# A change to a kernel

A Trainium2 kernel in raw Bass. Each change is traced through the code before it is run; then its result is given, and at the end why.

## The inputs

From the reference program:

~~~python
kernel_name = 'mk_gnn_resnorm_d4_gnn_r8_6271f7'
~~~

The reference program's inputs, by name, type and shape:

~~~text
x: float32 [6250, 64]
src: int32 [200000]
dst: int32 [200000]
edge_attr_16: float32 [200000, 16]
edge_attr_32: float32 [200000, 32]
edge_weight: float32 [200000]
L0_gnn_W_edge: float32 [2, 64, 16]
L0_gnn_b_edge: float32 [2, 64]
L0_gnn_W_pre: float32 [2, 64, 192]
L0_gnn_b_pre: float32 [2, 64]
L0_gnn_W_post: float32 [2, 64, 1024]
L0_gnn_b_post: float32 [2, 64]
L0_gnn_W_lin: float32 [2, 64, 64]
L0_gnn_b_lin: float32 [2, 64]
L0_gnn_bn_gamma: float32 [2, 64]
L0_gnn_bn_beta: float32 [2, 64]
L3_gnn_mW1: float32 [160, 128]
L3_gnn_mb1: float32 [128]
L3_gnn_mW2: float32 [128, 64]
L3_gnn_mb2: float32 [64]
L3_gnn_uW1: float32 [128, 128]
L3_gnn_ub1: float32 [128]
L3_gnn_uW2: float32 [128, 64]
L3_gnn_ub2: float32 [64]
~~~

## The kernel

This version passes the check below. Parts that the changes do not touch are left out, as marked.

~~~python
import numpy as np
import concourse.bass as bass
from concourse import mybir
from contextlib import ExitStack
N, E, F, FE16, FE32, HID = 6250, 200000, 64, 16, 32, 128
P = 128
NB = -(-N // P)
NP = NB * P
TG = 16
GE = TG * P
NI = -(-E // (2 * GE))
NG = 2 * NI
EP = NG * GE
NT = EP // P
SUB = 4
SE = GE // SUB
ST = TG // SUB
D4 = 4
NGR = NP // D4
GB = P // D4
AW = NB * D4
STEPS = 2 * NG * TG
SG = TG
SC = -(-STEPS // P)
SPARE = TG
BLK = GB * AW
BIG = 1.7e38
AVG = float(np.log(17.0))
EPS = 1e-5
CB = 7
NC4 = -(-NB // 4)
KINDS = ["pna", "pna", "mlp"]
NPASS = len(KINDS)
W_OF = {"pna": 4 * F, "mlp": HID}
assert NT + NGR <= STEPS + 1
def before(per_pass):
    out = [0]
# ... lines 38 to 44 stand in the diff
MIDS = {"pna": 4, "mlp": 1}
# ... lines 46 to 56 stand in the diff
SQRTS = [("log",)] + [(n, l, c) for l in (0, 1) for n, m in (("agg", NB // CB), ("bn", 1)) for c in range(m)] \
    + [("ln", 0), ("norm",), ("ln", 1), ("ln", 2), ("ln", 3)]
ORD = {s: n + 1 for n, s in enumerate(SQRTS)}
def build(nc, inp, out):
    f32, bf16, i32 = mybir.dt.float32, mybir.dt.bfloat16, mybir.dt.int32
    ALU, ACT, AX = mybir.AluOpType, mybir.ActivationFunctionType, mybir.AxisListType.X
    ctx = ExitStack()
    with ctx:
        def sb(name, shape, dt=f32):
            return ctx.enter_context(nc.sbuf_tensor(name, shape, dt))
# ... lines 67 to 73 stand in the diff
        same_d = nc.dram_tensor("same_d", (SC * P + 1,), f32).ap()
        dest_d = nc.dram_tensor("dest_d", (SC * P,), i32).ap()
        group_d = nc.dram_tensor("group_d", ((NGR + SPARE) * P, AW), f32).ap()
        scan_d = {k: nc.dram_tensor(f"scan_{k}", (EP, w), f32).ap() for k, w in W_OF.items()}
        scan_store = {k: v.rearrange("(g p t) w -> g p (t w)", p=P, t=TG) for k, v in scan_d.items()}
        arena = sb("arena", [P, NB * 4 * F])
        ident = sb("ident", [P, P])
        lim_buf = sb("lim_buf", [P, 2 * SE])
        ones = sb("ones", [P, P])
        down = lim_buf[:, 0:P]
        corner = lim_buf[:, P:2 * P]
        sgn = sb("sgn", [P, 1])
        nid = sb("nid", [P, NB])
        valid = sb("valid", [P, NB])
        cnt = sb("cnt", [P, NB])
        nz = sb("nz", [P, NB])
# ... lines 90 to 93 left out
        eidx = sb("eidx", [P, NB], i32)
        cur = sb("cur", [P, NB, F])
        acc = sb("acc", [P, NB, F])
        tmp = sb("tmp", [P, NB, F])
        adst = sb("adst", [P, NB, F])
        xt = sb("xt", [F, NP])
# ... lines 100 to 106 stand in the diff
        same = sb("same", [P, 2, SG])
        attr = sb("attr", [FE32, 2, GE])
        gat = sb("gat", [P, 2 * GE])
        mid = sb("mid", [P, 4 * SE])
        dest = sb("dest", [1, 2, SG], i32)
        stage = sb("stage", [P, 2, 4, AW])
# ... lines 113 to 119 stand in the diff
        igrp = ints[0:NB, 288:288 + GB]
        lim = lim_buf[:, :].rearrange("p (r n) -> p r n", r=2)
        qm = mid[:, 0:4 * SE].rearrange("p (r k n) -> p r k n", r=2, k=2)
        proj = [sb(f"proj{l}", [F, 2 * F]) for l in range(2)]
        projb = [sb(f"projb{l}", [1, 2 * F]) for l in range(2)]
# ... lines 125 to 130 left out
        p3 = sb("p3", [F, 2 * HID])
        p3b = sb("p3b", [1, 2 * HID])
        w1c = sb("w1c", [FE32, HID])
        w2 = sb("w2", [HID, F])
        u1a = sb("u1a", [F, HID])
        u1b = sb("u1b", [F, HID])
        ub1 = sb("ub1", [HID, 1])
        u2 = sb("u2", [HID, F])
        ps = ctx.enter_context(nc.psum_tensor("ps", [P, 8, 512], f32))
        rows_out = {k: arena[:, 0:2 * TG * w].rearrange("p (q n) -> p q n", q=2) for k, w in W_OF.items()}
        scan = arena[:, 8192:12288].rearrange("p (k n) -> p k n", k=2)
        ugat = arena[:, 4096:8192].rearrange("p (q t f) -> p q t f", q=2, f=HID)
        gat_m = gat[:, :].rearrange("p (q t f) -> p q t f", q=2, f=HID)
# ... lines 144 to 149 stand in the diff
        ends = {k: arena[:, 0:NB * w].rearrange("p (b w) -> p b w", w=w) for k, w in W_OF.items()}
        agg = gat[:, 0:CB * 5 * F].rearrange("p (b c) -> p b c", c=5 * F)
        aggt = gat[:, CB * 5 * F:CB * 5 * F + 6 * P].rearrange("p (r k n) -> p r k n", r=2, k=3)
        vu = arena[:, 0:NB * 2 * HID].rearrange("p (b w) -> p b w", w=2 * HID)
        used = [0]
        def carve(rows, *free):
            n = int(np.prod(free))
            part = mid[0:rows, used[0]:used[0] + n]
            used[0] += n
            return part.rearrange("p (k n) -> p k n", k=free[0]) if len(free) > 1 else part
        dcur = arena[:, 0:NT].bitcast(i32)
        dprev = arena[:, NT:2 * NT].bitcast(i32)
        keep0 = keep[:, 0, 0:NT]
        lasti = arena[:, 2 * NT:3 * NT].bitcast(i32)
        lastf = arena[:, 3 * NT:4 * NT]
        lcmp = arena[:, 4 * NT:5 * NT]
        drow = arena[:, 0:NP].rearrange("p (b n) -> p b n", n=P).bitcast(i32)
        dcmp = arena[:, NP:2 * NP].rearrange("p (b n) -> p b n", n=P)
        tcount = st1
        tidx = carve(P, NB).bitcast(i32)
        pdst = arena[:, 0:SC * P].rearrange("p (c n) -> p c n", n=P)
        psrc = arena[:, SC * P:2 * SC * P].rearrange("p (c n) -> p c n", n=P)
        pw = arena[:, 2 * SC * P:3 * SC * P].rearrange("p (c n) -> p c n", n=P)
        in_group = tmp[:, 0:NB // 2 * 2, :].rearrange("p (b r) f -> p b (r f)", r=2)
        pblk = gat[:, 0:SC * P].rearrange("p (c n) -> p c n", n=P)
        slotf = arena[:, 0:NGR]
        scmp = arena[:, NGR:2 * NGR]
        slots = arena[:, 2 * NGR:3 * NGR].bitcast(i32)
# ... lines 178 to 215 left out
        ld = [sem(f"group_loaded{q}") for q in range(2)]
        gt = [[sem(f"gathered{q}_{s}") for s in range(SUB)] for q in range(2)]
# ... lines 218 to 229 left out
        same_ok = sem("same_group_made")
        same_st = sem("same_group_stored")
        hot = sem("one_hots_made")
        bld = sem("pair_products")
        acd = sem("pair_rows_added")
# ... lines 235 to 241 stand in the diff
        lnp = sem("block_product")
        ltc = sem("block_product_kept")
        lbt = sem("block_product_turned")
        go_pe = sem("block_turns_begun")
        lnc = sem("block_rows_copied")
        lxr = sem("propagation_input_ready")
        zt = sem("turned")
        md = sem("mid_ready")
        scn = sem("scanned")
# ... lines 251 to 255 left out
        staged = sem("indices_staged")
        go = sem("group_gathers_begun")
        go_sp = sem("group_fetches_begun")
# ... lines 259 to 264 left out
        tab = sem("table_stored")
# ... lines 266 to 288 left out
        def reach(eng, s, base, rel):
            if isinstance(rel, int):
                rel = max(rel, 0)
                if base + rel == 0:
                    return
            eng.wait_ge(s, rel + base)
# ... lines 295 to 315 left out
        def _(sp):
            sp.dma_start(dcur, inp["dst_pad"][1:1 + EP].rearrange("(p n) -> p n", p=P)).then_inc(ld_d, 16)
            sp.dma_start(dprev, inp["dst_pad"][0:EP].rearrange("(p n) -> p n", p=P)).then_inc(ld_d, 16)
            sp.dma_start(lasti, inp["dst_last"].partition_broadcast(P)).then_inc(ld_d, 16)
            def w(dst, src):
                wl.append(1)
                sp.dma_start(dst, src).then_inc(ld_w, 16)
# ... lines 323 to 347 left out
            sp.dma_start(keep_d.rearrange("g n -> (g n)").rearrange("(p n) -> p n", p=P), keep0).then_inc(keep_st, 16)
# ... lines 349 to 352 left out
            sp.dma_start(slots[:, :], ends_d.partition_broadcast(P)).then_inc(slot_ld, 16)
# ... lines 354 to 366 left out
            def store_pairs(k, g, s, q):
                n = SUB * g + s
                reach(sp, acd, PR0[k], 4 * (n + 1))
                sp.sem_inc(go_sp, 1)
                for m in range(4):
                    v = sp.value_load(dest[0:1, q, 4 * s + m:4 * s + m + 1], min_val=0, max_val=(NGR + SPARE - 1) * P)
                    sp.dma_start(group_d[bass.ds(v, P), :], stage[:, s % 2, m, :]).then_inc(ast[s % 2], 16)
            for k, kind in enumerate(KINDS):
                if k == 2:
# ... lines 376 to 385 stand in the diff
                                         group_d[0:NGR * P, :].rearrange("(n g p) w -> n p g w", g=GB, p=P)[
                                             b, :, :, :]).then_inc(ablk_ld[(r + j) % 2], 16)
                        blocks(sp, load_block)
# ... lines 389 to 401 stand in the diff
                        if kind == "pna":
                            sp.dma_start(attr[0:FE16, q, :], inp["a16_g"][g, :, :]).then_inc(ld[q], 16)
                            at = bass.ds(PR0[k] + g * SG, SG)
                            sp.dma_start(step_in[:, q, :, :], step_d[:, :, at]).then_inc(ld[q], 16)
                            sp.dma_start(same[:, q, :], same_d[at].partition_broadcast(P)).then_inc(ld[q], 16)
                            sp.dma_start(dest[:, q, :], dest_d[at].rearrange("(a n) -> a n", a=1)).then_inc(ld[q], 16)
# ... lines 408 to 415 stand in the diff
                        store_pairs(k, NG - 1, s, 1)
                if k == 1:
                    sp.wait_ge(bns, 3)
                    sp.dma_start(adst[:, :, :], inp["x"].rearrange("(b p) f -> p b f", p=P)).then_inc(xin, 16)
            sp.wait_ge(fin, 1)
            full = N // P
            sp.dma_start(out[0:full * P, :].rearrange("(b p) f -> p b f", p=P), acc[:, 0:full, :]).then_inc(outs, 16)
            sp.dma_start(out[full * P:N, :], acc[0:N - full * P, full, :]).then_inc(outs, 16)
            sp.wait_ge(outs, 32)
        @block.gpsimd
        def _(pool):
            pool.memset(ident[:, :], 0.0).then_inc(made, 1)
            pool.memset(ones[:, :], 1.0).then_inc(made, 1)
            pool.memset(lim_buf[:, 0:2 * P], 0.0).then_inc(made, 1)
# ... lines 430 to 435 left out
            pool.affine_select(out=ident[:, :], in_=ident[:, :], compare_op=ALU.not_equal, fill=1.0,
# ... lines 437 to 442 left out
            for b in range(NB):
                pool.indirect_dma_start(drow[:, b, :], None, inp["dst_tiles"],
                                        bass.IndirectOffsetOnAxis(ap=tidx[:, b:b + 1], axis=0)).then_inc(drow_ok, 16)
            pool.wait_ge(pair_ok, 1)
            for c in range(SC):
                for dst, src in ((pdst.bitcast(i32), "dst_tiles"), (psrc.bitcast(i32), "src_tiles"), (pw, "w_tiles")):
                    pool.indirect_dma_start(dst[:, c, :], None, inp[src], bass.IndirectOffsetOnAxis(
# ... lines 450 to 478 stand in the diff
                for b in range(NB):
                    pool.indirect_dma_start(ends[kind][:, b, :], None, scan_d[kind], bass.IndirectOffsetOnAxis(
                        ap=eidx[:, b:b + 1], axis=0)).then_inc(er, 16)
        @block.vector
        def _(dve):
            chain = [0]
            def link(ins):
                chain[0] += 1
                ins.then_inc(dch, 1)
                dve.wait_ge(dch, chain[0])
            dve.wait_ge(ld_d, 48)
            dve.tensor_tensor(keep0, dcur, dprev, ALU.is_equal).then_inc(keep_ok, 1)
# ... lines 491 to 497 left out
            link(dve.memset(p3b[:, 0:HID], 0.0))
            dve.wait_ge(made, 11)
            link(dve.tensor_copy(nid[:, :], inid))
            dve.tensor_copy(sid[:, :], isid)
            dve.tensor_copy(iota_c[:, :], icol)
            dve.tensor_copy(spare[:, :], isp)
            link(dve.tensor_copy(endg[:, :], igrp))
            link(dve.memset(stage[:, :, :, :], 0.0))
            link(dve.tensor_scalar(valid[:, :], nid[:, :], float(N), None, ALU.is_lt))
# ... lines 507 to 531 left out
            dve.tensor_scalar(st2[:, :], st1[:, :], 1.0, None, ALU.add).then_inc(rq, 1)
# ... lines 533 to 551 left out
            dve.tensor_tensor(gsm[:, :], gs[:, :], ps[:, 5, 0:SC], ALU.is_equal).then_inc(same_in, 1)
# ... lines 553 to 559 left out
            dve.tensor_scalar(desti[:, :], destf[:, :], float(P), None, ALU.mult).then_inc(dest_ok, 1)
# ... lines 561 to 586 left out
            dve.tensor_copy(psrc, psrc.bitcast(i32)).then_inc(pkey_ok, 1)
            def layer_norm(n, src, res):
                link(dve.reduce_sum(st1[:, :], src[:, :, :], AX))
                link(dve.tensor_scalar(st1[:, :], st1[:, :], 1.0 / F, None, ALU.mult))
                link(dve.tensor_tensor(src[:, :, :], src[:, :, :], bcast(st1[:, :], F), ALU.subtract))
                link(dve.tensor_tensor(tmp[:, :, :], src[:, :, :], src[:, :, :], ALU.mult))
                link(dve.reduce_sum(st2[:, :], tmp[:, :, :], AX))
                dve.tensor_scalar(st2[:, :], st2[:, :], 1.0 / F, EPS, ALU.mult, ALU.add).then_inc(rq, 1)
                dve.wait_ge(rs, ORD["ln", n])
                link(dve.reciprocal(st2[:, :], st2[:, :]))
                link(dve.tensor_tensor(res[:, :, :], src[:, :, :], bcast(st2[:, :], F), ALU.mult))
            def projection(k):
                for j in range(PJN[k]):
                    dve.wait_ge(pjp, PJ0[k] + j + 1)
                    if k == 2:
                        n = min(2, NB - 2 * j)
                        dve.tensor_copy(vu[:, 2 * j:2 * j + n, :], ps[:, 4 + j % 4, 0:n * 2 * HID].rearrange(
                            "p (b w) -> p b w", b=n)).then_inc(pjs, 1)
                    else:
                        n = min(4, NB - 4 * j)
                        v = ps[:, 4 + j % 4, 0:n * 2 * F].rearrange("p (b w) -> p b w", b=n)
                        dve.tensor_copy(tmp[:, 4 * j:4 * j + n, :], v[:, :, 0:F])
                        dve.tensor_copy(adst[:, 4 * j:4 * j + n, :], v[:, :, F:2 * F]).then_inc(pjs, 1)
                dve.wait_ge(pjs, PJ0[k] + PJN[k])
                dve.memset(st2[:, 0:1], 0.0).then_inc(tbr, 1)
            def one_hots(q, s):
                cols = step_in[:, q, :, 4 * s:4 * s + 4]
                dve.tensor_tensor(hot_l[:, s % 2, :, :], iota_c[:, 0:P].unsqueeze(1).broadcast_to([P, 4, P]),
                                  bcast(cols[:, 1, :], P), ALU.is_equal).then_inc(hot, 1)
# ... lines 616 to 621 stand in the diff
                        g = 2 * i + q
# ... lines 623 to 631 stand in the diff
                            reach(dve, scn, SC0[k], SCANS[kind] * n)
                            here = slice(s * SE, (s + 1) * SE)
                            last = (s * SE - 1) % GE
                            dve.tensor_tensor_scan(scan[:, 0, here], keep[:, q, here], data,
                                                   scan[:, 0, last:last + 1], ALU.mult, ALU.add).then_inc(scn, 1)
                            if kind == "pna":
                                dve.tensor_tensor_scan(scan[:, 1, here], lim[:, s % 2, :], qm[:, s % 2, 1, :],
                                                       scan[:, 1, last:last + 1], ALU.min, ALU.max).then_inc(scn, 1)
                                reach(dve, bld, ONE0[k], n + 1)
                                reach(dve, ast[s % 2], 128 * NG * k, 64 * (2 * g + s // 2))
                                for m in range(4):
                                    reach(dve, acd, PR0[k], 4 * n + m)
                                    last_row = stage[:, s % 2, m - 1, :] if m else stage[:, 1 - s % 2, 3, :]
                                    dve.scalar_tensor_tensor(
                                        out=stage[:, s % 2, m, :], in0=last_row,
                                        scalar=same[:, q, 4 * s + m:4 * s + m + 1],
                                        in1=ps[:, 2 + m // 2, (m % 2) * AW:(m % 2 + 1) * AW],
                                        op0=ALU.mult, op1=ALU.add).then_inc(acd, 1)
                turns(dve, body)
                dve.wait_ge(er, ER0[k + 1])
            def pna_nodes(l):
                e = ends["pna"]
                for c in range(NB // CB):
                    bs = slice(c * CB, (c + 1) * CB)
                    reach(dve, atp, NB * l, c * CB)
                    mean, mn, mx, std, ssum = (agg[:, :, f * F:(f + 1) * F] for f in range(5))
                    rd, z = bcast(rden[:, bs], F), bcast(nz[:, bs], F)
# ... lines 659 to 664 left out
                    dve.tensor_scalar(std, std, 0.0, EPS, ALU.max, ALU.add).then_inc(rq, 1)
# ... lines 666 to 671 left out
                    dve.tensor_tensor(ssum, mean, bcast(cnt[:, bs], F), ALU.mult).then_inc(agr, 1)
                    for b in range(c * CB, (c + 1) * CB):
# ... lines 674 to 678 left out
                        dve.scalar_tensor_tensor(out=acc[:, b, :], in0=o[:, 2 * F:3 * F], scalar=att[:, b:b + 1],
                                                 in1=acc[:, b, :], op0=ALU.mult, op1=ALU.add).then_inc(oms, 1)
                dve.wait_ge(oms, NB * (l + 1))
                v = valid[:, NB - 1:NB]
                dve.tensor_scalar(acc[:, NB - 1, :], acc[:, NB - 1, :], v, None, ALU.mult).then_inc(bns, 1)
                dve.wait_ge(bnp, 2 * l + 1)
                fold = ps[:, 0, 0:7 * F].rearrange("p (b f) -> p f b", f=F)
                link(dve.reduce_sum(mu[:, :], fold, AX))
                link(dve.tensor_scalar(mu[:, :], mu[:, :], 1.0 / N, None, ALU.mult))
                mub = mu[:, :].unsqueeze(1).broadcast_to([P, NB, F])
                link(dve.tensor_tensor(acc[:, :, :], acc[:, :, :], mub, ALU.subtract))
                link(dve.tensor_scalar(acc[:, NB - 1, :], acc[:, NB - 1, :], v, None, ALU.mult))
                dve.tensor_tensor(tmp[:, :, :], acc[:, :, :], acc[:, :, :], ALU.mult).then_inc(bns, 1)
                dve.wait_ge(bnp, 2 * l + 2)
                link(dve.reduce_sum(sd[:, :], fold, AX))
                dve.tensor_scalar(sd[:, :], sd[:, :], 1.0 / N, EPS, ALU.mult, ALU.add).then_inc(rq, 1)
                dve.wait_ge(rs, ORD["bn", l, 0])
                link(dve.reciprocal(sd[:, :], sd[:, :]))
                link(dve.tensor_tensor(sd[:, :], sd[:, :], gam[l][:, :], ALU.mult))
                sdb = sd[:, :].unsqueeze(1).broadcast_to([P, NB, F])
                bb = bet[l][:, :].unsqueeze(1).broadcast_to([P, NB, F])
                link(dve.tensor_tensor(acc[:, :, :], acc[:, :, :], sdb, ALU.mult))
                link(dve.tensor_tensor(acc[:, :, :], acc[:, :, :], bb, ALU.add))
                if l == 0:
                    dve.tensor_scalar(cur[:, :, :], acc[:, :, :], 0.0, None, ALU.max).then_inc(xr, 1)
                else:
                    link(dve.tensor_scalar(acc[:, :, :], acc[:, :, :], 0.0, None, ALU.max))
                    dve.wait_ge(xin, 16)
                    link(dve.tensor_tensor(acc[:, :, :], acc[:, :, :], adst[:, :, :], ALU.add))
                    layer_norm(0, acc, cur)
                    dve.memset(first_rows[:, :, F], 1.0).then_inc(lxr, 1)
                    dve.tensor_copy(first_rows[:, :, 0:F], cur[:, :, :]).then_inc(lxr, 1)
            dve.wait_ge(ld_w, 16 * len(wl))
            link(dve.memset(scan[:, :, GE - 1:GE], 0.0))
# ... lines 713 to 719 stand in the diff
            link(dve.reciprocal(norm[:, :], st2[:, :]))
            link(dve.tensor_tensor(acc[:, :, :], acc[:, :, :], cur[:, :, :], ALU.add))
            layer_norm(1, acc, cur)
            nb = bcast(norm[:, :], F)
            link(dve.tensor_copy(adst[:, :, :], cur[:, :, :]))
            dve.tensor_tensor(acc[:, :, :], cur[:, :, :], nb, ALU.mult).then_inc(lxr, 1)
            for j in (3, 4):
                dve.wait_ge(lnc, (j + 1) * NB)
                link(dve.tensor_tensor(tmp[:, :, :], tmp[:, :, :], nb, ALU.mult))
                link(dve.tensor_tensor(adst[:, :, :], adst[:, :, :], tmp[:, :, :], ALU.add))
                if j == 3:
                    dve.tensor_tensor(acc[:, :, :], tmp[:, :, :], nb, ALU.mult).then_inc(lxr, 1)
            link(dve.tensor_scalar(adst[:, :, :], adst[:, :, :], 1.0 / 3.0, None, ALU.mult))
            link(dve.tensor_tensor(adst[:, :, :], adst[:, :, :], cur[:, :, :], ALU.add))
            layer_norm(2, adst, cur)
# ... lines 735 to 740 stand in the diff
            link(dve.tensor_tensor(em, em, bcast(nz[:, :], HID), ALU.mult))
            dve.memset(st1[:, 0:1], 0.0).then_inc(agr, 1)
            for j, b, n in chunks(NB, 4):
                dve.wait_ge(m_a, j + 1)
                b2b = b2[:, :].unsqueeze(1).broadcast_to([P, n, F])
                link(dve.tensor_tensor(acc[:, b:b + n, :], b2b, bcast(cnt[:, b:b + n], F), ALU.mult))
                dve.tensor_tensor(acc[:, b:b + n, :], acc[:, b:b + n, :],
                                  ps[:, 1, 0:n * F].rearrange("p (b f) -> p b f", b=n), ALU.add).then_inc(m_as, 1)
                dve.wait_ge(m_o, j + 1)
                u2b = ub2[:, :].unsqueeze(1).broadcast_to([P, n, F])
                link(dve.tensor_tensor(acc[:, b:b + n, :], ps[:, 4, 0:n * F].rearrange("p (b f) -> p b f", b=n), u2b,
                                       ALU.add))
                dve.tensor_tensor(acc[:, b:b + n, :], acc[:, b:b + n, :], cur[:, b:b + n, :], ALU.add).then_inc(m_os, 1)
# ... lines 754 to 757 left out
        def _(act):
# ... lines 759 to 765 left out
            def evacuate(k, kind, g, s, q):
                w = W_OF[kind]
                n = SUB * g + s
# ... lines 769 to 772 left out
                if kind == "pna":
                    src = ps[:, 4 + 2 * (s % 2):6 + 2 * (s % 2), :].rearrange("p a n -> p (a n)")
                else:
                    src = ps[:, 4 + s, :]
                act.activation(o, src, ACT.Copy).then_inc(ev, 1)
                if s == SUB - 1:
                    reach(act, ev, ONE0[k], n + 1)
                    act.dma_start(scan_store[kind][g, :, :], rows_out[kind][:, q, 0:TG * w]).then_inc(st[q], 16)
# ... lines 781 to 845 left out
            for j, b, n in chunks(NB, 4):
                act.wait_ge(m_e, j + 1)
                act.activation(mid[:, 0:n * P], ps[:, 0, 0:n * P], ACT.Copy).then_inc(m_et, 1)
                act.wait_ge(m_t, j + 1)
                act.activation(mid[0:F, 512:512 + n * P], ps[0:F, 2, 0:n * P], ACT.Copy).then_inc(m_ts, 1)
                act.wait_ge(m_h, j + 1)
                act.activation(mid[:, 1024:1024 + n * P], ps[:, 3, 0:n * P], ACT.Relu, bias=ub1[:, 0:1]).then_inc(m_hs, 1)
            root(("ln", 3), st2[:, :])
        @block.tensor
        def _(pe):
            mm = pe.matmul
# ... lines 857 to 861 left out
            pe.transpose(ps[0:NB, 4, 0:P], ub[:, :], ident[:, :]).then_inc(ubp_ok, 1)
            pe.wait_ge(pair_ok, 1)
            mm(ps[:, 5, 0:SC], down, gs[:, :], start=True, stop=False)
            mm(ps[:, 5, 1:SC], corner, gs[:, 0:SC - 1], start=False, stop=True).then_inc(sh_ok, 1)
            pe.wait_ge(same_in, 1)
            pe.transpose(ps[0:SC, 6, P:2 * P], gs[:, :], ident[:, :])
            pe.transpose(ps[0:SC, 6, 0:P], gsm[:, :], ident[:, :]).then_inc(same_t, 1)
            for l in range(2):
# ... lines 870 to 875 left out
                for r in range(3):
                    for c in range(3):
# ... lines 878 to 880 left out
                        last = mm(o, wo[l][:, k0:k0 + m], wlt[l][:, :], start=True, stop=True)
                last.then_inc(wps, 1)
            pe.wait_ge(wcp, 2)
            pe.wait_ge(pkey_ok, 1)
            for c in range(SC):
                reach(pe, pair_s, 0, c - 3)
                for n, v in enumerate((pdst, psrc, pw)):
                    last = pe.transpose(ps[:, c % 4, n * P:(n + 1) * P], v[:, c, :], ident[:, :])
                last.then_inc(pair_t, 1)
            pe.wait_ge(pair_s, SC)
            def project(k):
                for j, b, n in chunks(NB, 4):
                    if j >= 4:
                        pe.wait_ge(xts, XT0[k] + j - 3)
                    for c in range(n):
                        last = pe.transpose(ps[0:F, j % 4, c * P:(c + 1) * P], cur[:, b + c, :], ident[:, :])
                    last.then_inc(xtp, 1)
                w, bias, m, per = (p3, p3b, 2 * HID, 2) if k == 2 else (proj[k], projb[k], 2 * F, 4)
                for j, b, n in chunks(NB, per):
# ... lines 900 to 902 left out
                    for c in range(n):
                        o = ps[:, 4 + j % 4, c * m:(c + 1) * m]
                        mm(o, xt[:, (b + c) * P:(b + c + 1) * P], w[:, :], start=True, stop=False)
                        last = mm(o, ones[0:1, :], bias[:, :], start=False, stop=True)
                    last.then_inc(pjp, 1)
            def pair_rows(k, g, s, q):
                if KINDS[k] != "pna":
                    return
                n = SUB * g + s
                reach(pe, hot, 5 * ONE0[k], 5 * (n + 1))
                reach(pe, acd, PR0[k], 4 * n)
                for m in range(4):
                    last = mm(ps[:, 2 + m // 2, (m % 2) * AW:(m % 2 + 1) * AW], hot_l[:, s % 2, m, :],
                              hot_r[:, s % 2, m, :], start=True, stop=True)
                last.then_inc(bld, 1)
            def turn_back(k, kind, g, s, q):
                n = SUB * g + s
                reach(pe, scn, SC0[k], SCANS[kind] * (n + 1))
                reach(pe, ev, ONE0[k], n - (1 if kind == "pna" else 3))
                w = W_OF[kind]
                for t in range(ST):
                    c0 = s * SE + t * P
                    if kind == "pna":
                        o = ps[:, 4 + 2 * (s % 2) + t // 2, (t % 2) * 256:(t % 2) * 256 + 256]
                        pe.transpose(o[:, 0:P], scan[:, 0, c0:c0 + P], ident[:, :])
                        last = pe.transpose(o[:, P:2 * P], scan[:, 1, c0:c0 + P], ident[:, :])
                    else:
                        last = pe.transpose(ps[:, 4 + s, t * w:(t + 1) * w], scan[0:w, 0, c0:c0 + P], ident[0:w, 0:w])
                last.then_inc(bt, 1)
            def edges(k, kind):
# ... lines 933 to 954 stand in the diff
                            behind(i, q, s, 2, lambda *at: turn_back(k, kind, *at))
                turns(pe, body)
                pair_rows(k, NG - 1, SUB - 1, 1)
                for s in (SUB - 2, SUB - 1):
                    turn_back(k, kind, NG - 1, s, 1)
            for l in range(2):
# ... lines 961 to 963 left out
                edges(l, "pna")
                for b in range(NB):
# ... lines 966 to 969 left out
                    for c in range(3):
                        m = P if c < 2 else F
                        last = pe.transpose(ps[0:m, b % 2, c * P:(c + 1) * P], agg[:, b % CB, c * P:c * P + m],
                                            ident[:, :])
                    last.then_inc(atp, 1)
# ... lines 975 to 977 left out
                    mm(o, xt[:, b * P:(b + 1) * P], wx[l][:, :], start=True, stop=False)
                    mm(o, ones[0:1, :], wxb[l][:, :], start=False, stop=False)
                    for c in range(3):
                        m = P if c < 2 else F
                        last = mm(o, aggt[0:m, b % 2, c, :], wpost[l][0:m, c, :], start=False, stop=(c == 2))
                    last.then_inc(omp, 1)
                for v in range(2):
                    pe.wait_ge(bns, 2 * l + v + 1)
                    src = acc if v == 0 else tmp
                    for j in range(7):
                        last = mm(ps[:, 0, 0:7 * F], ones[:, :],
                                  src[:, 7 * j:7 * j + 7, :].rearrange("p b f -> p (b f)"), start=(j == 0), stop=(j == 6))
# ... lines 990 to 995 stand in the diff
                    pe.wait_ge(lxr, max(2, j))
                else:
                    pe.wait_ge(lnc, NB * j)
                def turn(b, r):
                    reach(pe, ltc, NB * j, b + 1)
                    reach(pe, lnc, NB * j, b - 1)
                    pe.sem_inc(go_pe, 1)
                    pe.transpose(ps[:, 2 + r, 0:m], outt[0:m, r, :], ident[0:m, 0:m]).then_inc(lbt, 1)
                def product(b, c, r):
# ... lines 1005 to 1007 left out
                    for sh in range(NB):
                        last = mm(ps[0:m, r, 0:P], rows[:, sh, :], ablk[:, slot, :, sh],
                                  start=(sh == 0), stop=(sh == NB - 1))
                    last.then_inc(lnp, 1)
# ... lines 1012 to 1019 left out
            edges(2, "mlp")
            pe.wait_ge(agr, 2 * (NB // CB) + 1)
            for j, b, n in chunks(NB, 4):
                reach(pe, m_et, 0, j)
                for c in range(n):
                    last = pe.transpose(ps[:, 0, c * P:(c + 1) * P], ends["mlp"][:, b + c, :], ident[:, :])
                last.then_inc(m_e, 1)
                pe.wait_ge(m_et, j + 1)
                reach(pe, m_as, 0, j)
                for c in range(n):
                    last = mm(ps[:, 1, c * F:(c + 1) * F], mid[:, c * P:(c + 1) * P], w2[:, :], start=True, stop=True)
                last.then_inc(m_a, 1)
                pe.wait_ge(m_as, j + 1)
                for c in range(n):
                    last = pe.transpose(ps[0:F, 2, c * P:(c + 1) * P], acc[:, b + c, :], ident[:, :])
                last.then_inc(m_t, 1)
                pe.wait_ge(m_ts, j + 1)
                mm(ps[:, 3, 0:n * P], u1b[:, :], mid[0:F, 512:512 + n * P], start=True, stop=False)
                mm(ps[:, 3, 0:n * P], u1a[:, :], xt[:, b * P:(b + n) * P], start=False, stop=True).then_inc(m_h, 1)
                pe.wait_ge(m_hs, j + 1)
                reach(pe, m_os, 0, j)
                for c in range(n):
                    last = mm(ps[:, 4, c * F:(c + 1) * F], mid[:, 1024 + c * P:1024 + (c + 1) * P], u2[:, :],
                              start=True, stop=True)
                last.then_inc(m_o, 1)
def kernel(**inputs):
    import numpy as np
# ... lines 1047 to 1049 left out
    a = {k: np.asarray(v) for k, v in inputs.items()}
    x = np.zeros((NP, F), a["x"].dtype)
    x[:N] = a["x"]
    def padded(v, fill):
        out = np.full((EP,) + v.shape[1:], fill, v.dtype)
# ... lines 1055 to 1066 stand in the diff
        "a16_g": features_first(padded(a["edge_attr_16"], 0)), "a32_g": features_first(padded(a["edge_attr_32"], 0)),
        "wpT": np.ascontiguousarray(a["L0_gnn_W_pre"].transpose(0, 2, 1)),
        "wlT": np.ascontiguousarray(a["L0_gnn_W_lin"].transpose(0, 2, 1)),
        "we": a["L0_gnn_W_edge"], "be": a["L0_gnn_b_edge"], "bp": a["L0_gnn_b_pre"], "bo": a["L0_gnn_b_post"],
        "bl": a["L0_gnn_b_lin"], "wo": a["L0_gnn_W_post"], "gam": a["L0_gnn_bn_gamma"], "bet": a["L0_gnn_bn_beta"],
        "mw1": a["L3_gnn_mW1"], "mb1": a["L3_gnn_mb1"], "mw2": a["L3_gnn_mW2"], "mb2": a["L3_gnn_mb2"],
        "uw1": a["L3_gnn_uW1"], "ub1": a["L3_gnn_ub1"], "uw2": a["L3_gnn_uW2"], "ub2": a["L3_gnn_ub2"],
    }
    nc = bacc.Bacc("TRN2", target_bir_lowering=False, num_devices=1)
    inp = {n: nc.dram_tensor(f"in_{n}", v.shape, mybir.dt.from_np(v.dtype), kind="ExternalInput").ap()
           for n, v in arrays.items()}
    out = nc.dram_tensor("out_0", (N, F), mybir.dt.float32, kind="ExternalOutput").ap()
    build(nc, inp, out)
    r = run(nc, [{f"in_{n}": np.ascontiguousarray(v) for n, v in arrays.items()}], core_ids=[0])
    return r.results[0]["out_0"]
~~~

## The check

Each version is built for the chip and then run in the instruction-level simulator with its race detector on. The run must end, and the outputs must be finite and agree with the reference within bounds. A version can fail by a data race, a semaphore race, a deadlock, NaN or inf, wrong values, a read of memory that it has not written, or a refusal by the build. The simulator fills memory that was never written with NaN and refuses most reads of bytes that still belong to an earlier tile. The race detector takes semaphore waits and drains, with what follows from them, as order. Queue order serves between TensorE's matmuls and transposes, except in the row-tile case below; on another engine it does not order a compute instruction's write after an earlier compute instruction's read, whatever the distance. It also counts as data races, when nothing orders them, two engines on one PSUM bank and 32-partition quadrant, reads included; two matmuls from different row tiles of one tiling mode into one bank and quadrant; and two Pool instructions in which different Q7 cores both read or both write the same 16 partitions, the cores being counted from each operand's start partition. A wait on an engine's compute instruction covers its earlier compute instructions. Most reads of SBUF or PSUM bytes last written under another tensor's name are refused, padding included.

## Change 1, to the kernel above

~~~diff
--- before.py
+++ after.py
@@ -38,7 +38,7 @@
     for kind in KINDS:
         out.append(out[-1] + per_pass[kind])
     return out
-LOADS = {"pna": 5, "mlp": 2}
+LOADS = {"pna": 5, "mlp": 3}
 LD0 = before({k: 16 * NI * v for k, v in LOADS.items()})
 SCANS = {"pna": 2, "mlp": 1}
 SC0 = before({k: NG * SUB * v for k, v in SCANS.items()})
@@ -46,11 +46,12 @@
 MD0 = before({k: NG * SUB * v for k, v in MIDS.items()})
 ONE0 = before({k: NG * SUB for k in SCANS})
 PR0 = before({"pna": NG * SG, "mlp": 0})
-SG0 = before({"pna": NG, "mlp": 2 * NG})
+SG0 = before({"pna": NG, "mlp": NG})
 ST0 = before({k: 16 * NI for k in SCANS})
 ER0 = before({k: 16 * NB for k in SCANS})
-TABLES = {"pna": 1, "mlp": 2}
-GT0 = before({k: 16 * NI * ST * v for k, v in TABLES.items()})
+GT0 = before({k: 16 * NI * ST for k in SCANS})
+TC = -(-NT // P)
+UR = 2 * NP + P
 XT0 = {0: 0, 1: NC4, 2: 2 * NC4}
 PJN = {0: NC4, 1: NC4, 2: -(-NB // 2)}
 PJ0 = {0: 0, 1: NC4, 2: 2 * NC4}
@@ -67,7 +68,9 @@
         def sem(name):
             return ctx.enter_context(nc.semaphore(name))
         vtab = nc.dram_tensor("vtab", (NP, HID), f32).ap()
-        utab = nc.dram_tensor("utab", (NP, HID), f32).ap()
+        utab = nc.dram_tensor("utab", (UR, HID), f32).ap()
+        rank_d = nc.dram_tensor("rank_d", (NG, GE), bf16).ap()
+        base_d = nc.dram_tensor("base_d", (TC * P,), i32).ap()
         keep_d = nc.dram_tensor("keep_d", (NG, GE), bf16).ap()
         ends_d = nc.dram_tensor("ends_d", (NGR,), i32).ap()
         step_d = nc.dram_tensor("step_d", (P, 3, SC * P), f32).ap()
@@ -100,7 +103,6 @@
         st1 = sb("st1", [P, NB])
         st2 = sb("st2", [P, NB])
         idx = sb("idx", [P, 2, TG], i32)
-        idx2 = sb("idx2", [P, 2, TG], i32)
         src_all = sb("src_all", [P, NT], i32)
         keep = sb("keep", [P, 2, GE], bf16)
         step_in = sb("step_in", [P, 2, 3, SG])
@@ -113,7 +115,6 @@
         iota_c = sb("iota_c", [P, AW])
         b2, ub2 = iota_c[:, 0:F], iota_c[:, F:2 * F]
         mu, sd = mid[:, 0:F], mid[:, F:2 * F]
-        dst_all = stage[:, :, :, :].rearrange("p r m n -> p (r m n)").bitcast(i32)
         ints = lim_buf[:, 2 * P:1024].bitcast(i32)
         inid, isid, icol = ints[:, 0:NB], ints[:, NB:NB + SC], ints[:, 80:80 + AW]
         isp = ints[0:SC, 320:320 + P]
@@ -144,6 +145,18 @@
         hots = cur[:, :, :].rearrange("p b f -> p (b f)")[:, 0:8 * (P + AW)].rearrange("p (r n) -> p r n", r=2)
         hot_l = hots[:, :, 0:4 * P].rearrange("p r (m n) -> p r m n", m=4)
         hot_r = hots[:, :, 4 * P:4 * (P + AW)].rearrange("p r (m n) -> p r m n", m=4)
+        tile_keep = keep[:, 0, 0:TC * P].rearrange("p (c n) -> p c n", n=P)
+        rank = keep[:, 1, 0:TC * P].rearrange("p (c n) -> p c n", n=P)
+        begins = mid[:, 256:256 + TC * P // 2].bitcast(bf16).rearrange("p (c n) -> p c n", n=P)
+        inner = mid[:, 1088:1088 + TC * P // 2].bitcast(bf16).rearrange("p (c n) -> p c n", n=P)
+        tri = lim_buf[:, 0:P]
+        begun, begun_sum, begun_run, places = (lim_buf[:, P + 64 * v:P + 64 * v + TC + NB] for v in range(4))
+        placei = lim_buf[:, P + 256:P + 256 + TC + NB].bitcast(i32)
+        first = lim_buf[:, P + 320:P + 320 + TC]
+        empty = lim_buf[:, P + 384:P + 384 + NB]
+        zero = lim_buf[:, 2 * SE - 1:2 * SE]
+        rank_in = tmp[:, :, :].rearrange("p b f -> p (b f)")[:, 0:GE].bitcast(bf16).rearrange("p (q n) -> p q n", q=2)
+        rank_hot = arena[:, 10240:11264].rearrange("p (r n) -> p r n", r=2)
         outt = mid[0:F + 1, 0:2 * P].rearrange("p (r n) -> p r n", r=2)
         ablk = arena[:, :].rearrange("p (r d s) -> p r d s", r=2, s=NB)
         first_rows = gat[:, 0:NB * (F + 1)].rearrange("p (b f) -> p b f", f=F + 1)
@@ -235,7 +248,16 @@
         ast = [sem(f"pair_rows_stored{r}") for r in range(2)]
         samen_ld = sem("next_flags_loaded")
         dest_ok = sem("pair_places_made")
-        dst_ld = sem("destinations_loaded")
+        rk_go = sem("tile_keep_cleared")
+        rk_ld = sem("tile_keep_loaded")
+        rk_in = sem("begun_counted")
+        rk_sum = sem("begun_summed")
+        rk_ok = sem("ranks_made")
+        rk_st = sem("ranks_stored")
+        spread = sem("rows_put_by_rank")
+        bse = [sem(f"bases_loaded{q}") for q in range(2)]
+        win = [[sem(f"window_loaded{q}_{s}") for s in range(SUB)] for q in range(2)]
+        rh = sem("rank_hots_made")
         b2_ld = sem("late_biases_loaded")
         dest_st = sem("pair_places_stored")
         ablk_ld = [sem(f"block_loaded{r}") for r in range(2)]
@@ -376,10 +398,25 @@
                     sp.wait_ge(er, ER0[2])
                     for q in range(2):
                         sp.wait_ge(ast[q], 256 * NG)
-                    sp.dma_start(dst_all, inp["dst_t"]).then_inc(dst_ld, 16)
-                    sp.dma_start(b2, inp["mb2"].partition_broadcast(P)).then_inc(b2_ld, 16)
-                    sp.dma_start(ub2, inp["ub2"].partition_broadcast(P)).then_inc(b2_ld, 16)
+                    sp.wait_ge(rk_go, 1)
+                    flat = keep_d.rearrange("g n -> (g n)")
+                    full = NT // P
+                    sp.dma_start(tile_keep[:, 0:full, :], flat[0:full * P * P].rearrange(
+                        "(c p n) -> p c n", p=P, n=P)).then_inc(rk_ld, 16)
+                    sp.dma_start(tile_keep[0:NT % P, full, :], flat[full * P * P:EP].rearrange(
+                        "(p n) -> p n", n=P)).then_inc(rk_ld, 16)
                     for j in range(5):
+                        if j == 2:
+                            sp.wait_ge(rk_ok, 1)
+                            flat = rank_d.rearrange("g n -> (g n)")
+                            sp.dma_start(flat[0:full * P * P].rearrange("(c p n) -> p c n", p=P, n=P),
+                                         rank[:, 0:full, :]).then_inc(rk_st, 16)
+                            sp.dma_start(flat[full * P * P:EP].rearrange("(p n) -> p n", n=P),
+                                         rank[0:NT % P, full, :]).then_inc(rk_st, 16)
+                            sp.dma_start(base_d.rearrange("(c p) -> p c", p=P), placei[:, 0:TC],
+                                         allow_slow_non_contiguous=True).then_inc(rk_st, 16)
+                            sp.dma_start(b2, inp["mb2"].partition_broadcast(P)).then_inc(b2_ld, 16)
+                            sp.dma_start(ub2, inp["ub2"].partition_broadcast(P)).then_inc(b2_ld, 16)
                         def load_block(b, c, r):
                             reach(sp, lnp, 0, NB * j + b - 1)
                             sp.dma_start(ablk[:, (r + j) % 2, :, :].rearrange("p (g d) s -> p g (d s)", g=GB),
@@ -389,13 +426,39 @@
                 sp.wait_ge(tbr, k + 1)
                 if kind == "mlp":
                     sp.dma_start(vtab.rearrange("(b p) f -> p b f", p=P), vu[:, :, 0:HID]).then_inc(tab, 16)
-                    sp.dma_start(utab.rearrange("(b p) f -> p b f", p=P), vu[:, :, HID:2 * HID]).then_inc(tab, 16)
+                    sp.dma_start(utab[0:NP, :].rearrange("(b p) f -> p b f", p=P),
+                                 vu[:, :, HID:2 * HID]).then_inc(tab, 16)
+                    sp.dma_start(utab[NP:NP + P, :], vu[:, 0, HID:2 * HID]).then_inc(tab, 16)
+                    sp.wait_ge(rk_st, 48)
+                    sp.dma_start(dest[:, 0, :], base_d[0:SG].rearrange("(a n) -> a n", a=1)).then_inc(bse[0], 16)
+                    sp.wait_ge(spread, 16 * NB)
                 else:
                     for h in range(2):
                         sp.dma_start(vtab[:, h * F:(h + 1) * F].rearrange("(b p) f -> p b f", p=P),
                                      tmp[:, :, :]).then_inc(tab, 16)
+                def windows(i, q):
+                    g = 2 * i + q
+                    at = bass.ds((g + 1) * SG, SG)
+                    sp.dma_start(dest[:, 1 - q, :], base_d[at].rearrange("(a n) -> a n", a=1)).then_inc(bse[1 - q], 16)
+                    sp.wait_ge(bse[q], 16 * (i + 1))
+                    sp.sem_inc(go_sp, 1)
+                    for s in range(SUB):
+                        if s == SUB - 1:
+                            reach(sp, scn, SC0[k], (g - 1) * SUB)
+                            sp.sem_inc(go_sp, 1)
+                            sp.dma_start(keep[:, q, :], keep_d[g, :].partition_broadcast(P)).then_inc(ld[q], 16)
+                            sp.dma_start(rank_in[:, q, :], rank_d[g, :].partition_broadcast(P)).then_inc(ld[q], 16)
+                            sp.dma_start(attr[:, q, :], inp["a32_g"][g, :, :]).then_inc(ld[q], 16)
+                        reach(sp, zt, ONE0[k], SUB * (g - 2) + s + 1)
+                        sp.sem_inc(go_sp, 1)
+                        for t in range(s * ST, (s + 1) * ST):
+                            v = sp.value_load(dest[0:1, q, t:t + 1], min_val=0, max_val=NP)
+                            sp.dma_start(ugat[:, q, t, :], utab[bass.ds(v, P), :]).then_inc(win[q][s], 16)
                 def body(i):
                     for q in range(2):
+                        if kind == "mlp":
+                            windows(i, q)
+                            continue
                         reach(sp, scn, SC0[k], (2 * i + q - 1) * SUB * SCANS[kind])
                         g = 2 * i + q
                         sp.dma_start(keep[:, q, :], keep_d[g, :].partition_broadcast(P)).then_inc(ld[q], 16)
@@ -408,8 +471,6 @@
                             if not (isinstance(i, int) and i == 0 and q == 0):
                                 for s in range(SUB):
                                     store_pairs(k, g - 1, s, 1 - q)
-                        if kind == "mlp":
-                            sp.dma_start(attr[:, q, :], inp["a32_g"][g, :, :]).then_inc(ld[q], 16)
                 turns(sp, body)
                 if kind == "pna":
                     for s in range(SUB):
@@ -450,29 +511,26 @@
                         ap=ts[:, c:c + 1], axis=0)).then_inc(pair_ld, 16)
             need = 0
             for k, kind in enumerate(KINDS):
-                need += 32
+                need += 48 if kind == "mlp" else 32
                 pool.wait_ge(tab, need)
-                if k == 2:
-                    pool.wait_ge(dst_ld, 16)
+                if kind == "mlp":
+                    for b in range(NB):
+                        pool.indirect_dma_start(utab, bass.IndirectOffsetOnAxis(
+                            ap=placei[:, TC + b:TC + b + 1], axis=0), vu[:, b, HID:2 * HID], None).then_inc(spread, 16)
                 def body(i):
                     for q in range(2):
                         g = 2 * i + q
                         for s in range(SUB):
-                            reach(pool, gt[q][s], GT0[k], 16 * ST * TABLES[kind] * i)
+                            reach(pool, gt[q][s], GT0[k], 16 * ST * i)
                         pool.sem_inc(go, 1)
                         pool.tensor_copy(idx[:, q, :], src_all[:, bass.ds(g * TG, TG)]).then_inc(staged, 1)
-                        if kind == "mlp":
-                            pool.tensor_copy(idx2[:, q, :], dst_all[:, bass.ds(g * TG, TG)]).then_inc(staged, 1)
-                        reach(pool, staged, SG0[k], TABLES[kind] * (g + 1))
+                        reach(pool, staged, SG0[k], g + 1)
                         for s in range(SUB):
                             reach(pool, zt, ONE0[k], SUB * (g - 2) + s + 1)
                             pool.sem_inc(go, 1)
                             for t in range(s * ST, (s + 1) * ST):
                                 pool.indirect_dma_start(gat_m[:, q, t, :], None, vtab, bass.IndirectOffsetOnAxis(
                                     ap=idx[:, q, t:t + 1], axis=0)).then_inc(gt[q][s], 16)
-                                if kind == "mlp":
-                                    pool.indirect_dma_start(ugat[:, q, t, :], None, utab, bass.IndirectOffsetOnAxis(
-                                        ap=idx2[:, q, t:t + 1], axis=0)).then_inc(gt[q][s], 16)
                 turns(pool, body)
                 for q in range(2):
                     pool.wait_ge(st[q], ST0[k + 1])
@@ -616,6 +674,37 @@
                 for m in range(4):
                     dve.tensor_scalar(hot_r[:, s % 2, m, :], iota_c[:, :], cols[:, 0, m:m + 1],
                                       cols[:, 2, m:m + 1], ALU.is_equal, ALU.mult).then_inc(hot, 1)
+            def make_ranks():
+                dve.wait_ge(rk_ld, 32)
+                link(dve.tensor_scalar(begins, tile_keep, -1.0, 1.0, ALU.mult, ALU.add))
+                link(dve.tensor_copy(first, begins[:, :, 0]))
+                link(dve.reduce_sum(begun[:, 0:TC], begins, AX))
+                link(dve.tensor_copy(begun[:, TC:TC + NB], nz[:, :]))
+                dve.tensor_scalar(tri, iota_c[:, 0:P], nid[:, 0:1], None, ALU.is_gt).then_inc(rk_in, 1)
+                link(dve.memset(begins[:, :, 0], 0.0))
+                link(dve.memset(inner, 1.0))
+                link(dve.memset(inner[:, :, 0], 0.0))
+                link(dve.memset(zero, 0.0))
+                link(dve.tensor_tensor_scan(rank.rearrange("p c n -> p (c n)"), inner.rearrange("p c n -> p (c n)"),
+                                            begins.rearrange("p c n -> p (c n)"), zero, ALU.mult, ALU.add))
+                dve.wait_ge(rk_sum, 1)
+                link(dve.tensor_copy(begun_sum, ps[:, 7, 64:64 + TC + NB]))
+                for part in (slice(0, TC), slice(TC, TC + NB)):
+                    link(dve.tensor_tensor_scan(begun_run[:, part], ones[:, part], begun_sum[:, part], zero,
+                                                ALU.mult, ALU.add))
+                link(dve.tensor_tensor(places, begun_run, begun_sum, ALU.subtract))
+                link(dve.tensor_tensor(places, places, ps[:, 7, 0:TC + NB], ALU.add))
+                link(dve.tensor_tensor(places[:, 0:TC], places[:, 0:TC], first, ALU.add))
+                link(dve.tensor_scalar(places[:, 0:TC], places[:, 0:TC], -1.0, None, ALU.add))
+                link(dve.tensor_scalar(empty, nid[:, :], float(NP + P), None, ALU.add))
+                link(dve.tensor_tensor(places[:, TC:], places[:, TC:], empty, ALU.subtract))
+                link(dve.tensor_tensor(places[:, TC:], places[:, TC:], nz[:, :], ALU.mult))
+                link(dve.tensor_tensor(places[:, TC:], places[:, TC:], empty, ALU.add))
+                dve.tensor_copy(placei, places).then_inc(rk_ok, 1)
+            def rank_hots(q, s, n):
+                reach(dve, zt, ONE0[2], n - 1)
+                dve.tensor_scalar(rank_hot[:, s % 2, :], rank_in[:, q, s * SE:(s + 1) * SE], nid[:, 0:1], None,
+                                  ALU.is_equal).then_inc(rh, 1)
             def segment_scans(k, kind):
                 def body(i):
                     for q in range(2):
@@ -623,9 +712,11 @@
                         reach(dve, ld[q], LD0[k], 16 * LOADS[kind] * (i + 1))
                         for s in range(SUB):
                             n = SUB * g + s
-                            if kind == "pna":
-                                for ahead in range(0 if s == 0 else s + 1, min(s + 2, SUB)):
+                            for ahead in range(0 if s == 0 else s + 1, min(s + 2, SUB)):
+                                if kind == "pna":
                                     one_hots(q, ahead)
+                                else:
+                                    rank_hots(q, ahead, SUB * g + ahead)
                             reach(dve, md, MD0[k], MIDS[kind] * (n + 1))
                             data = qm[:, s % 2, 0, :]
                             reach(dve, bt, ONE0[k], n - SUB + 1)
@@ -713,7 +804,10 @@
             for l in range(2):
                 projection(l)
                 segment_scans(l, "pna")
+                if l == 1:
+                    dve.memset(keep[:, 0, :], 1.0).then_inc(rk_go, 1)
                 pna_nodes(l)
+            make_ranks()
             dve.wait_ge(lnc, 3 * NB)
             dve.tensor_scalar(st2[:, :], norm[:, :], 1.0, None, ALU.max).then_inc(rq, 1)
             dve.wait_ge(rs, ORD["norm",])
@@ -735,6 +829,7 @@
             link(dve.memset(scan[:, :, GE - 1:GE], 0.0))
             dve.memset(st1[:, 0:1], 0.0).then_inc(xr, 1)
             projection(2)
+            dve.wait_ge(spread, 16 * NB)
             segment_scans(2, "mlp")
             dve.wait_ge(b2_ld, 32)
             em = ends["mlp"]
@@ -933,22 +1028,27 @@
                 def body(i):
                     for q in range(2):
                         g = 2 * i + q
+                        for s in range(SUB):
+                            reach(pe, gt[q][s], GT0[k], 16 * ST * (i + 1))
+                            if kind == "mlp":
+                                pe.wait_ge(win[q][s], 16 * ST * (i + 1))
                         reach(pe, ld[q], LD0[k], 16 * LOADS[kind] * (i + 1))
                         for s in range(SUB):
                             n = SUB * g + s
                             z = ps[:, s % 2, :]
-                            reach(pe, gt[q][s], GT0[k], 16 * ST * TABLES[kind] * (i + 1))
                             reach(pe, md, MD0[k], MIDS[kind] * (n - 1))
                             if kind == "pna":
                                 mm(z, gw[k][:, :], attr[0:FE16, q, s * SE:(s + 1) * SE], start=True, stop=False)
                             if kind == "mlp":
+                                reach(pe, rh, 0, n + 1)
                                 mm(z, w1c[:, :], attr[:, q, s * SE:(s + 1) * SE], start=True, stop=False)
                             for t in range(ST):
                                 tt = s * ST + t
                                 last = mm(z[:, t * P:(t + 1) * P], gat_m[:, q, tt, :], ident[:, :],
                                           start=False, stop=(t == ST - 1 and kind == "pna"))
                                 if kind == "mlp":
-                                    last = mm(z[:, t * P:(t + 1) * P], ugat[:, q, tt, :], ident[:, :],
+                                    last = mm(z[:, t * P:(t + 1) * P], ugat[:, q, tt, :],
+                                              rank_hot[:, s % 2, t * P:(t + 1) * P],
                                               start=False, stop=(t == ST - 1))
                             last.then_inc(zt, 1)
                             behind(i, q, s, 1, lambda *at: pair_rows(k, *at))
@@ -990,6 +1090,10 @@
                     last.then_inc(bnp, 1)
             loaded = [0, 0]
             for j in range(5):
+                if j == 1:
+                    pe.wait_ge(rk_in, 1)
+                    mm(ps[:, 7, 0:TC + NB], tri, begun, start=True, stop=True)
+                    mm(ps[:, 7, 64:64 + TC + NB], ones[:, :], begun, start=True, stop=True).then_inc(rk_sum, 1)
                 rows = [first_rows, acc, tmp, acc, acc][j]
                 m = F + 1 if j == 0 else F
                 if j in (0, 3, 4):
@@ -1055,12 +1159,12 @@
         out[:E] = v
         return out
     src, w = padded(a["src"], 0), padded(a["edge_weight"], 0)
-    dst, dst0 = padded(a["dst"], NP), padded(a["dst"], 0)
+    dst = padded(a["dst"], NP)
     before_first = np.full((1,), -1, dst.dtype)
     def features_first(v):
         return np.ascontiguousarray(v.reshape(NG, GE, v.shape[1]).transpose(0, 2, 1))
     arrays = {
-        "x": x, "src_t": np.ascontiguousarray(src.reshape(NT, P).T), "dst_t": np.ascontiguousarray(dst0.reshape(NT, P).T),
+        "x": x, "src_t": np.ascontiguousarray(src.reshape(NT, P).T),
         "dst_pad": np.concatenate([before_first, dst]), "dst_tiles": dst.reshape(NT, P),
         "src_tiles": src.reshape(NT, P), "w_tiles": w.reshape(NT, P),
         "dst_last": np.ascontiguousarray(dst.reshape(NT, P)[:, P - 1]),
~~~

### Trace

1. Hunks in order.
 - LOADS mlp goes 2 to 3, SG0 mlp goes to NG, TABLES is dropped, TC and UR are added.
 - utab grows to UR rows; rank_d and base_d are new in DRAM.
 - idx2, dst_all and dst_ld go.
 - New views: tile_keep and rank in keep; begins and inner in mid; tri, begun, begun_sum, begun_run, places, placei, first, empty, zero in lim_buf; rank_in in tmp; rank_hot in arena.
 - New semaphores: rk_*, spread, bse, win, rh.
 - SP loads tile_keep, stores ranks and bases at j == 2, stores utab twice and runs windows().
 - Pool scatters vu into utab and no longer gathers it.
 - DVE gains make_ranks, rank_hots, a memset of keep and a wait on spread.
 - PE waits for all gt and win at a group's start, multiplies by rank_hot, and puts two matmuls into bank 7 at j == 1.

2. Constants: NB=49, NP=6272, NI=49, NG=98, NT=1568, TC=13, full=12, NT%P=32, UR=12672. tile_keep takes 1664 of 2048 columns. begins is mid 256:1088, inner 1088:1920, of 2048. outt, which the block products use concurrently, ends at 256. In lim_buf: tri 0:128; the four 62-wide fields start at 128, 192, 256, 320; placei is 384:446, first 448:461, empty 512:561, zero 1023. Nothing overlaps.

3. Is every rank input written? `dve.memset(keep[:, 0, :], 1.0).then_inc(rk_go, 1)` precedes both loads by `sp.wait_ge(rk_go, 1)`. Column 12 gets only partitions 0:32; the rest keep 1.0 and become begins=0. The earlier reads of keep by the scans are before the memset: er follows the scan stores, which follow turn_back's wait on scn. make_ranks waits rk_ld 32, the full count of both DMAs.

4. Arithmetic. tri[p,j]=1 for j>p, so the first matmul gives the count over lower partitions; ones gives column totals. begun_run minus begun_sum is the exclusive column sum. Base = begins before the tile + first − 1, the rank of the tile's first destination. The rank scan resets at n=0 through inner=0, with begins[0] cleared only after begun and first were taken (each by link). Ranks reach 127 at most, exact in bf16. A nonempty node gets its nz rank, an empty one nid+6400, at most 12671 < 12672. This takes nz as a 0/1 flag; its definition is left out.

5. Operand legality: each DVE instruction has at most one PSUM input, e.g. `ps[:, 7, 0:TC + NB]` against places. reduce_sum writes fp32. The scan into rank writes bf16; values are small integers, and the Trainium skill gives the Vector engine fp32 compute. Whether the builder objects to a bf16 scan output is not shown. Two SBUF inputs all start at partition 0.

6. Does bank 7 collide? At j == 1 PE waits rk_in, which follows pna_nodes(1), so DVE's earlier PSUM reads are done, and ACT's evacuations precede er. Block products print banks 0 to 3. The second matmul's start clears bits, not data, as the Trainium skill's PSUM page says, so columns 0:62 survive. DVE reads after rk_sum; project(2) reaches the bank only after later DVE results.

7. Deadlock around ranks? SP issues tile_keep loads, then blocks for j=0 and j=1, and only at j == 2 waits rk_ok. PE gives rk_sum at the start of j=1, whose rk_in DVE reaches from rk_ld alone. DVE posted lxr 2 before make_ranks, so j=0 runs. No cycle.

8. iota_c: tri is its last reader as an iota, before rk_ok; b2 and ub2 are loaded after `sp.wait_ge(rk_ok, 1)`. In order.

9. Table and scatter. tab by mlp: 64+48=112, three DMAs. Pool waits 112, hence also tbr and rk_ok through SP, so vu and placei are ready. Initial stores cover rows 0:6272 and 6272:6400. Scatter rows are unique across the 49 DMAs, so no byte is written twice without order. SP and DVE both wait spread 784. vu spans all 12544 arena columns, and ugat (4096:8192), scan and rank_hot (10240:11264) are written only after that; the tab stores' reads are behind Pool's wait. rank_hot lies in scan[:, 1], unused in mlp.

10. Could a window read NaN? v is at most 6250 (padding's destination included), so rows stay below 6378 < 6400, all finite. Padding edges hit a finite row and no real node. max_val NP holds. base_d reaches index 1583 in the last prefetch, of 1664 written.

11. bse counts: 16 before the loop; windows(0,0) loads dest[1] and waits bse[0] ≥ 16; windows(0,1) loads dest[0] and waits bse[1] ≥ 16; windows(1,0) waits bse[0] ≥ 32, met by the former. Last trip: a load for g=98 nobody uses. Does the prefetch into dest[1-q] race the value_loads just before it? Each value_load gives a register that SP's own next DMA takes as its address, so the sequencer holds the value before it issues the later dest DMA. That closes it as program flow on the issuing sequencer.

12. windows reuse, g=2: s=0 waits zt ≥ 1, so z of group 0, sub 0, has read ugat[q]. At s=3 scn ≥ base+4: group 0 is scanned, so keep, rank_in (rank_hots precede the scans on DVE) and attr (through md and zt) are free. ld gets 48 a trip, matching LOADS 3. win gets 64 per trip and PE waits 64(i+1); the next trip's DMAs follow zt, which follows that wait. No mixed increments.

13. rh: s=0 makes hots 0 and 1, s=1 makes 2, s=2 makes 3, s=3 none: one per n, in order, 392. `reach(dve, zt, ONE0[2], n - 1)` means z of n−2, the last reader of slot n%2, is done. At a group's start hot 4g+1 needs zt ≥ 4g, all of the previous group, whose z matmuls need nothing from this group. Closed.

14. PE's wait for the whole group: group g's windows need scans of g−2. The last of those needs bt ≥ 4(g−2), turned behind z 4(g−2)+1, well before group g. For pna, gathers of g need zt of g−2 only, and loads for g go out before store_pairs(g−1). pair_rows for 4g−1 follows z(4g), which those satisfy. No cycle. gt: 64 a trip per (q,s), GT0 3136 per pass, and the staged counts 98 per pass both agree.

15. The product: ugat[p,f] against rank_hot[p,e] gives utab[base+rank(e)] at edge e of tile g*16+t, the src_t tiling. rank_in's tmp is last used by layer_norm(2) before tbr, and next by layer_norm(3) after er. Clean.

16. Weighing: no fault stands. The riskiest new access is the ugat window over arena bytes that held vu, closed by `sp.wait_ge(spread, 16 * NB)`. Residual doubt lies in the bf16 scan output, `allow_slow_non_contiguous`, the detector's view of the unordered scatters and the value_load reads. The forecast is a pass.

Verdict before the run: it passes the check (chance of passing: 77 in 100).

### Result

The version failed with a semaphore race.

~~~text
SemaphoreRace: The program ends on core 0 but no engine of the core is ordered after these semaphore increments. Wait for each on core 0 before the program ends (a plain Pool drain also waits for Pool's own DMAs):
  semaphore $152 bases_loaded0: SP (I-3204) (incremented it to 800)
~~~

## Trying a fix

The message says that `bases_loaded0`, semaphore 152, ends at 800 with no engine ordered after that SP increment. The name belongs to `bse[0]`. SP raises it by 16 once before the loop and once in each `windows(i, 1)`, which prefetches into `dest[:, 1 - q, :]`. With NI = 49 that is 16 * 50 = 800. The waits in `windows(i, 0)` reach only 16 * 49 = 784. Step 11 of the trace saw the unused load for g = 98 but not that its completion needs a wait. `bse[1]` is raised 49 times and awaited to 784. The change's prefetch one group ahead set this off. The repair supplies a wait for 800 before the program ends. Placed after `turns(sp, body)`, it stands behind the last prefetch, and the repeated body needs no case for its last trip.

~~~diff
--- before.py
+++ after.py
@@ -473,4 +473,6 @@
                                     store_pairs(k, g - 1, s, 1 - q)
                 turns(sp, body)
+                if kind == "mlp":
+                    sp.wait_ge(bse[0], 16 * (NI + 1))
                 if kind == "pna":
                     for s in range(SUB):
~~~

SP now waits for 800 on `bse[0]`, a count that its own 50 issued loads supply without help from another engine, so the last increment is covered and no deadlock can arise. `win`, `spread`, `rk_ld` and `rk_st` are already awaited to their full counts. No memory or base count changes. What remains is a value fault that this message could have hidden, in the ranks or the left-out definition of `nz`; a pass is likely. Chance of passing: 88 in 100.

The patched version passed the check.

The run confirms that the wait for 800 answers the message and that nothing else in the patched version is refused; it was not run on a chip. The patch cures the missing order. It gives up no part of the change, only the freedom of SP to go on before that last load has landed, and the unused load is still issued. It does not prove that omitting the load would also pass.

## Why change 1 failed

The deciding rule comes from the message: some engine must be ordered after every DMA's increment before the program ends, whether or not anything reads the loaded bytes. Before the change the loads into `dest` counted on `ld[q]`, one for each group that used them, and the waits on `ld[q]` took in each trip's full count.

No printed line reads the bytes of that last load, and its source lies inside `base_d`. The output of this run on a chip would therefore not change, so only the checker objects to it here (not run). The rule on the Trainium skill's DMA page that a semaphore must be 0 at first DMA use points to a risk only if the increment landed after the program's end.

The trace in hindsight. Step 11 went wrong. It wrote "Last trip: a load for g=98 nobody uses", then turned to whether the prefetch races the `value_load`s. It assumed that data without a reader needs no wait, and never set the total of the increments beside the last wait. The printed prefetch line, the load before the loop and the wait were enough to show the gap.

The step checked the waits for `bse[0]` and `bse[1]` only on the first trips, where both are met.

Step 9 is false in one harmless detail: `link(dve.memset(scan[:, :, GE - 1:GE], 0.0))` writes `scan` before `projection(2)`, and so before the wait on `spread`. `vu` then covers those columns. The first scan starts from a finite value there, which the first edge's keep of 0 removes.

Step 16's "no fault stands" is false by the gap of step 11. It then listed the bf16 scan output, `allow_slow_non_contiguous`, the scatters and the `value_load` reads as the doubts. All of them also stand in the patched version, which passed, so the check refused none of them. The counts in steps 12, 13 and 9, among them LOADS 3, `rh` 392 and `spread` 784, hold.

To carry over. When a change adds a prefetch that runs one trip ahead, total each semaphore's increments and compare them with the last wait on it; under this checker even a final load that nothing uses needs some engine ordered after its increment before the program ends, by a wait or, for Pool's own DMAs, by a plain Pool drain.
